# Two-layer mixture-of-experts transformer with linear and causal softmax attention

A Trainium2 kernel in raw Bass, and a series of changes to it. Each change is traced through the code, then its result is given.

The kernel runs 8192 tokens in 16 groups of 512 through linear attention, causal softmax attention and expert layers, with group 0 unrolled and the other 15 in a `Fori` loop on each engine. TensorE does projections, transposes and expert matmuls into eight PSUM banks, with the fp32 operands of the q, k and v projections and expert matmuls split into a high and a low part and three matmuls for each such product. ScalarE evaluates exponentials and SiLU and copies banks out, VectorE does scans, reductions, normalisation and routing, and GpSimd does elementwise products and part of the splits. Buffers mostly have one or two slots, and semaphores counted per group and per unit order each writer against its readers. Inside the vector engine's own stream, `dve.drain()`, a wait on the writer's semaphore, or a wait on another engine that has itself waited for the write separates a write from a dependent read.

## The inputs

The reference program's inputs, by name, type and shape:

~~~text
L0_attn_hidden_states: float32 [32, 256, 128]
L0_attn_w_q: float32 [128, 128]
L0_attn_w_k: float32 [128, 128]
L0_attn_w_v: float32 [128, 128]
L0_attn_w_o: float32 [128, 128]
L0_attn_gate: float32 [16]
L0_attn_memories: float32 [4, 16, 8, 8]
L0_attn_memory_norms: float32 [4, 16, 8]
L0_ffn_router_w: float32 [8, 128]
L0_ffn_expert_bias: float32 [8]
L0_ffn_w1: float32 [8, 256, 128]
L0_ffn_w3: float32 [8, 256, 128]
L0_ffn_w2: float32 [8, 128, 256]
L0_ffn_sw1: float32 [2, 256, 128]
L0_ffn_sw3: float32 [2, 256, 128]
L0_ffn_sw2: float32 [2, 128, 256]
L1_attn_Wq: float32 [128, 1024]
L1_attn_bq: float32 [1024]
L1_attn_Wkv: float32 [128, 256]
L1_attn_bkv: float32 [256]
L1_attn_Wo: float32 [1024, 128]
L1_ffn_gate_w: float32 [32, 128]
L1_ffn_expert_gate: float32 [32, 64, 128]
L1_ffn_expert_up: float32 [32, 64, 128]
L1_ffn_expert_down: float32 [32, 128, 64]
L1_ffn_shared_gate_w: float32 [64, 128]
L1_ffn_shared_up_w: float32 [64, 128]
L1_ffn_shared_down_w: float32 [128, 64]
~~~

## The kernel

This version passes the check below. Parts that the changes do not touch are left out, as marked.

~~~python
import math
from contextlib import ExitStack
import numpy as np
import concourse.bass as bass
from concourse import mybir
F32 = mybir.dt.float32
F32R = mybir.dt.float32r
BF16 = mybir.dt.bfloat16
U32 = mybir.dt.uint32
ALU = mybir.AluOpType
ACT = mybir.ActivationFunctionType
AX = mybir.AxisListType.X
P = 128
BATCH, SEQ, DM = 32, 256, 128
TOKENS = BATCH * SEQ
GT = 512
GROUPS = TOKENS // GT
TILES = GT // P
SEQS = GT // SEQ
L0_HEADS, L0_D, MEMS = 16, 8, 4
L1_HEADS = 8
L0_E, L0_HID, L0_SHARED = 8, 256, 2
L1_E, L1_HID = 32, 64
L1_GROUPS, L1_PER = 8, 4
EPS_DEN, EPS_LN, EPS_TOPK = 1e-6, 1e-5, 1e-12
SCALE = 1.0 / math.sqrt(P)
MASKED = -3.0e38
L0_TILES = (L0_E + L0_SHARED) * L0_HID // P
L1_TILES = L1_E * L1_HID // P + 1
REL = MEMS * L0_HEADS
DEN = REL + L0_HEADS
def wait(eng, sem, value):
    if isinstance(value, int) and value <= 0:
        return
    eng.wait_ge(sem, value)
def snapped(eng, value):
    return value if isinstance(value, int) else eng.to_reg(value)
def last_use(i, n, per, slots):
    if n >= slots:
        return i * per + n - slots + 1
    last = max(m for m in range(per) if m % slots == n % slots)
    return (i - 1) * per + last + 1
def build(nc, xT, w_l0, mem_bd, norms_bd, gate, w_ffn0, w_ffn1, router0, bias0, router1,
          w_l1, wo_l1, b_l1, bv_l1, peT, c_f32, c_tri, c_sel0, c_sel1, out):
    ctx = ExitStack()
    with ctx:
        def sb(name, shape, dt=F32):
            return ctx.enter_context(nc.sbuf_tensor(name, shape, dt))
        def sem(name):
            return ctx.enter_context(nc.semaphore(name))
        bank = [ctx.enter_context(nc.psum_tensor(f"bank{b}", [P, GT], F32)) for b in range(8)]
# ... lines 52 to 82 left out
        def sb0(name, shape, dt=F32):
            return only_l0.enter_context(nc.sbuf_tensor(name, shape, dt))
# ... lines 85 to 94 left out
        with nc.sbuf_tensor("raw", [P, 10, P], F32) as raw, nc.sbuf_tensor("gtmp", [P, 16], F32) as gtmp, \
                nc.Block() as block:
            @block.sync
            def _(sp):
                o = 0
                for dst, w in ((ident[:], P), (headsum[:], L0_HEADS), (blocksum[:], L0_D * P), (reset[:], GT),
                               (iota8[:], 8)):
                    src = c_f32[:, o:o + w]
                    if len(dst.shape) == 3:
                        src = src.rearrange("p (a b) -> p a b", a=dst.shape[1])
                    sp.dma_start(dst, src).then_inc(s_const, 16)
                    o += w
                sp.dma_start(spread[:], c_f32[0:DEN, o:o + (MEMS + 1) * P].rearrange("p (a b) -> p a b", a=MEMS + 1)).then_inc(s_const, 16)
# ... lines 108 to 125 left out
            def _(dve):
# ... lines 127 to 140 left out
                dve.wait_ge(s_const, 16 * 13)
                nc.vector.tensor_copy(ident_bf[:], ident[:]).then_inc(s_cast, 1)
                dve.wait_ge(s_cast, 1)
        def group(i, n=GT):
            return bass.ds(i * n, n)
        class Tail:
            def __init__(self, part, last=False, route=None):
                self.last, self.route = last, route
                self.y_ready = sem(f"{part}_y_ready")
# ... lines 150 to 154 left out
                self.feat_ready = sem(f"{part}_feat_ready")
                self.x_ready = sem(f"{part}_x_ready")
                self.stored = sem(f"{part}_stored")
            def pe_tokens(self, pe, i):
                wait(pe, self.y_ready, i + 1)
                if self.last:
                    wait(pe, self.z_ready, i)
                else:
                    wait(pe, self.x_ready, i)
                for t in range(TILES):
                    last = nc.tensor.transpose(bank[0][:, t * P:(t + 1) * P], y_sb[:, t * P:(t + 1) * P], ident[:])
                last.then_inc(self.tok_ready, 1)
            def pe_features(self, pe, i):
                if self.last:
                    return
                wait(pe, self.z_ready, i + 1)
                for t in range(TILES):
                    last = nc.tensor.transpose(bank[0][:, t * P:(t + 1) * P], z_sb[:, t, :], ident[:])
                last.then_inc(self.feat_ready, 1)
            def dve_stats(self, dve, i):
                dve.wait_ge(s_cast, 1)
                wait(dve, self.rstd_ready, i)
                wait(dve, self.tok_ready, i + 1)
                for t in range(TILES):
                    nc.vector.bn_stats(stats[:, t, :], bank[0][:, t * P:(t + 1) * P])
                dve.drain()
                for t in range(TILES):
                    last = nc.vector.bn_aggr(mv[:, t, :], stats[:, t, :])
                last.then_inc(self.stats_ready, 1)
            def pool_rstd(self, pool, i):
                pool.wait_ge(s_cast, 1)
                wait(pool, self.z_ready, i)
                wait(pool, self.stats_ready, i + 1)
                nc.gpsimd.tensor_scalar(var_eps[:], mv[:, :, 1], EPS_LN, None, ALU.add).then_inc(self.var_ready, 1)
                wait(pool, self.var_ready, i + 1)
                nc.gpsimd.tensor_tensor(rstd[:], var_eps[:], half[:], ALU.pow).then_inc(self.rstd_ready, 1)
            def dve_normalise(self, dve, i):
                if self.last:
                    wait(dve, self.stored, 16 * i)
                else:
                    wait(dve, self.feat_ready, i)
                wait(dve, self.rstd_ready, i + 1)
# ... lines 197 to 200 left out
            def act_resid(self, act, i):
                if self.route:
                    wait(act, self.route.logits_ready, i)
                wait(act, self.feat_ready, i + 1)
                if self.route:
                    nc.scalar.activation(xf[:], bank[0][:], ACT.Copy)
                act.wait_ge(s_cast, 1)
                nc.scalar.activation(resid[:, group(i)], bank[0][:], ACT.Copy).then_inc(self.x_ready, 1)
            def sp_store(self, sp, i):
                wait(sp, self.z_ready, i + 1)
                sp.dma_start(out[group(i), :].rearrange("(t p) f -> p t f", p=P), z_sb[:]).then_inc(self.stored, 16)
        class Split:
            def __init__(self, part):
                self.hi_ready, self.lo_ready = sem(f"{part}_x_hi_ready"), sem(f"{part}_x_lo_ready")
            def act_hi(self, act, i):
                nc.scalar.activation(x_hi[:], resid[:, group(i)], ACT.Copy).then_inc(self.hi_ready, 1)
            def pool_lo(self, pool, i):
                wait(pool, self.hi_ready, i + 1)
                pool.wait_ge(s_cast, 1)
                nc.gpsimd.tensor_tensor(x_lo[:], resid[:, group(i)], x_hi[:].bitcast(F32), ALU.subtract)\
                    .then_inc(self.lo_ready, 1)
        class Stream:
            def __init__(self, part, src, chunk):
                self.src, self.chunk = src, chunk
                self.loaded, self.hi_done, self.split = (sem(f"{part}_chunk_{n}") for n in ("loaded", "hi", "split"))
            def sp_load(self, sp, i):
                wait(sp, self.split, i)
                sp.dma_start(stage[:, 0:self.chunk], self.src[:, group(i, self.chunk)]).then_inc(self.loaded, 16)
            def pool_split(self, pool, i):
                c = self.chunk
                pool.wait_ge(s_cast, 1)
                wait(pool, self.loaded, 16 * i + 16)
                nc.gpsimd.tensor_copy(ffn_hi[:, group(i, c)], stage[:, 0:c]).then_inc(self.hi_done, 1)
                wait(pool, self.hi_done, i + 1)
                pool.wait_ge(s_cast, 1)
                nc.gpsimd.tensor_tensor(ffn_lo[:, group(i, c)], stage[:, 0:c], ffn_hi[:, group(i, c)].bitcast(F32),
                                        ALU.subtract).then_inc(self.split, 1)
        def three_pass(out_, w_hi, w_lo, m_hi, m_lo, start=True, stop=True):
            nc.tensor.matmul(out_, w_hi, m_hi, start=start, stop=False)
            nc.tensor.matmul(out_, w_hi, m_lo, start=False, stop=False)
            return nc.tensor.matmul(out_, w_lo, m_hi, start=False, stop=stop)
        def run(engine, first, rest):
            first(0)
            with engine.Fori(1, GROUPS) as i:
                rest(i)
        class Route:
            def __init__(self, part, e, router):
                self.e, self.router = e, router
                self.logits_ready = sem(f"{part}_logits_ready")
                self.pre_exp, self.exp_done = sem(f"{part}_route_pre_exp"), sem(f"{part}_route_exp")
                self.cw_ready = sem(f"{part}_cw_ready")
                self.part_done = sem(f"{part}_cw_part")
                self.cwT_psum = sem(f"{part}_cwT_psum")
                self.cwT_ready = sem(f"{part}_cwT_ready")
                self.logits = bank[1][:, 0:TILES * e].rearrange("p (t e) -> p t e", e=e)
                self.cwT_p = bank[1][:, GT // 2:GT].bitcast(BF16)
            def pe_logits(self, pe, i, tail):
                wait(pe, self.cwT_ready, i)
                wait(pe, tail.x_ready, i + 1)
                pe.wait_ge(s_cast, 1)
                for t in range(TILES):
                    last = nc.tensor.matmul(self.logits[:, t, :], xf[:, t * P:(t + 1) * P], self.router[:],
                                            start=True, stop=True)
                last.then_inc(self.logits_ready, 1)
            def pool_parts(self, pool, i):
                e = self.e
                pool.wait_ge(s_cast, 1)
                wait(pool, self.cwT_psum, i)
                wait(pool, self.cw_ready, i + 1)
                src = cw[:, :, 0:e]
                for k in range(3):
                    part = cw3[:, :, k * e:(k + 1) * e]
                    nc.gpsimd.tensor_copy(part, src).then_inc(self.part_done, 1)
                    wait(pool, self.part_done, 5 * i + 2 * k + 1)
                    if k < 2:
                        nc.gpsimd.tensor_tensor(rest_w[:, :, 0:e], src, part, ALU.subtract).then_inc(self.part_done, 1)
                        done = snapped(pool, 5 * i + 2 * k + 2)
                        pool.wait_ge(s_cast, 1)
                        wait(pool, self.part_done, done)
                        src = rest_w[:, :, 0:e]
            def pe_transpose(self, pe, i):
                e3 = 3 * self.e
                wait(pe, self.part_done, 5 * i + 5)
                for t in range(TILES):
                    last = nc.tensor.transpose(self.cwT_p[0:e3, t * P:(t + 1) * P], cw3[:, t, 0:e3], ident_bf[:])
                last.then_inc(self.cwT_psum, 1)
            def act_cwT(self, act, i):
                e3 = 3 * self.e
                wait(act, self.cwT_psum, i + 1)
                act.wait_ge(s_cast, 1)
                nc.scalar.activation(cwT[0:e3, group(i)], self.cwT_p[0:e3, :], ACT.Copy).then_inc(self.cwT_ready, 1)
        class RouteTop2(Route):
            def dve_1(self, dve, i):
                wait(dve, self.part_done, 5 * i)
                wait(dve, self.logits_ready, i + 1)
                nc.vector.tensor_tensor(lg[:, :, 0:8], self.logits, bias0_sb[:].unsqueeze(1).broadcast_to([P, TILES, 8]),
# ... lines 297 to 302 left out
                    nc.vector.max_index(idx[:, t, :], top[:, t, :], lg[:, t, 0:8])
                nc.vector.tensor_tensor(pair[:, 0, :], top[:, :, 1], top[:, :, 0], ALU.subtract).then_inc(self.pre_exp, 1)
            def act_exp(self, act, i):
                wait(act, self.pre_exp, i + 1)
                nc.scalar.activation(pair[:, 1, :], pair[:, 0, :], ACT.Exp).then_inc(self.exp_done, 1)
            def dve_2(self, dve, i):
                dve.drain()
                nc.vector.tensor_copy(idxf[:], idx[:])
                dve.drain()
                wait(dve, self.exp_done, i + 1)
                nc.vector.tensor_scalar(pair[:, 2, :], pair[:, 1, :], 1.0, None, ALU.add)
                dve.drain()
                nc.vector.reciprocal(pair[:, 2, :], pair[:, 2, :])
                dve.drain()
                nc.vector.tensor_tensor(pair[:, 3, :], pair[:, 1, :], pair[:, 2, :], ALU.mult)
                io = iota8[:].unsqueeze(1).broadcast_to([P, TILES, 8])
                for k, m in ((0, gmask), (1, gsum)):
                    nc.vector.tensor_tensor(m[:], io, idxf[:, :, k:k + 1].broadcast_to([P, TILES, 8]), ALU.is_equal)
                dve.drain()
                for k, m in ((2, gmask), (3, gsum)):
                    nc.vector.tensor_tensor(m[:], m[:], pair[:, k, :].unsqueeze(2).broadcast_to([P, TILES, 8]), ALU.mult)
                dve.drain()
                nc.vector.tensor_tensor(cw[:, :, 0:8], gmask[:], gsum[:], ALU.add).then_inc(self.cw_ready, 1)
        class RouteGrouped(Route):
            def act_exp(self, act, i):
                wait(act, self.logits_ready, i + 1)
                nc.scalar.activation(lg[:], self.logits, ACT.Exp, scale=-1.0).then_inc(self.exp_done, 1)
# ... lines 330 to 345 left out
            def dve_2(self, dve, i):
                for t in range(TILES):
                    nc.vector.tensor_tensor(eq4[:, t, :, :], iota8[:].unsqueeze(2).broadcast_to([P, 8, 4]),
                                            idxf[:, t, 0:4].unsqueeze(1).broadcast_to([P, 8, 4]), ALU.is_equal)
                dve.drain()
                nc.vector.tensor_reduce(gmask[:], eq4[:], AX, ALU.add)
                dve.drain()
                nc.vector.tensor_tensor(sg[:].rearrange("p t (g k) -> p (t g) k", k=L1_PER),
                                        sg[:].rearrange("p t (g k) -> p (t g) k", k=L1_PER),
                                        gmask[:].rearrange("p t g -> p (t g)").unsqueeze(2)
                                        .broadcast_to([P, TILES * 8, L1_PER]), ALU.mult)
                dve.drain()
                for t in range(TILES):
                    nc.vector.max(top[:, t, :], sg[:, t, :])
                dve.drain()
                for t in range(TILES):
                    nc.vector.match_replace(lg[:, t, :], top[:, t, :], sg[:, t, :], 0.0)
                nc.vector.tensor_reduce(pair[:, 0, :], top[:], AX, ALU.add)
                dve.drain()
                nc.vector.tensor_scalar(pair[:, 0, :], pair[:, 0, :], EPS_TOPK, None, ALU.max)
                nc.vector.tensor_tensor(sg[:], sg[:], lg[:], ALU.subtract)
                dve.drain()
                nc.vector.reciprocal(pair[:, 1, :], pair[:, 0, :])
                dve.drain()
                wait(dve, self.part_done, 5 * i)
                nc.vector.tensor_tensor(cw[:], sg[:], pair[:, 1, :].unsqueeze(2).broadcast_to([P, TILES, L1_E]),
                                        ALU.mult).then_inc(self.cw_ready, 1)
        def attention0():
            s = lambda n: sem(f"a0_{n}")
            route = RouteTop2("a0", L0_E, router0_sb)
            tail, split, stream = Tail("a0", route=route), Split("a0"), Stream("a0", w_ffn0, CH0)
            x_loaded = s("x_loaded")
            k_ready, q_ready, v_ready = s("k_ready"), s("q_ready"), s("v_ready")
            ek_ready, eq_ready = s("exp_k_ready"), s("exp_q_ready")
            sk_ready, sq_ready = s("sk_ready"), s("sq_ready")
            kv_ready, cum_ready = s("kv_ready"), s("cum_ready")
            qk_ready, qkv_ready = s("qk_ready"), s("qkv_ready")
# ... lines 383 to 388 left out
            ORDER = [MEMS, 0, 1, 2, 3]
            with ExitStack() as own:
                def tb(name, shape, dt=F32):
                    return own.enter_context(nc.sbuf_tensor(f"a0_{name}", shape, dt))
# ... lines 393 to 415 left out
                def _(pe):
                    def body(i):
                        wait(pe, split.lo_ready, i + 1)
                        wait(pe, kv_ready, 8 * i - 1)
                        three_pass(ring[0][:], wl0_hi[:, 1, :], wl0_lo[:, 1, :], x_hi[:], x_lo[:]).then_inc(k_ready, 1)
                        wait(pe, kv_ready, 8 * i)
                        three_pass(ring[1][:], wl0_hi[:, 0, :], wl0_lo[:, 0, :], x_hi[:], x_lo[:]).then_inc(q_ready, 1)
                        for e in range(L0_D):
                            if e == 0:
                                wait(pe, sk_ready, i + 1)
                            elif e == 1:
                                wait(pe, sq_ready, i + 1)
                            else:
                                wait(pe, kv_ready, 8 * i + e - 1)
                            three_pass(ring[e % 2][:], wl0_hi[:, 2 + e, :], wl0_lo[:, 2 + e, :], x_hi[:], x_lo[:])\
# ... lines 431 to 434 left out
                                    .then_inc(rel_ready, 1)
                            if e == 4:
                                wait(pe, qk_ready, i + 1)
                                nc.tensor.matmul(denP[REL:DEN, :], headsum[:], qkv[:, 2, :], start=True, stop=True)\
                                    .then_inc(den_ready, 1)
                            if e == 3:
                                pe.wait_ge(s_cast, 1)
                                wait(pe, rs_ready, i + 1)
                                nc.tensor.transpose(rsT, relsum[:], ident[0:REL, 0:REL]).then_inc(rsT_ready, 1)
                        pe.wait_ge(s_cast, 1)
                        wait(pe, w_ready, i + 1)
                        nc.tensor.transpose(wT, wrow[:], ident[0:SEQS, 0:SEQS]).then_inc(wT_ready, 1)
                        wait(pe, r_ready, i + 1)
                        for o, j in enumerate(ORDER):
                            wait(pe, qm_ready, last_use(i, o, 5, 2))
                            nc.tensor.matmul(spreadP[o % 2][:], spread[:, j, :], fac[:], start=True, stop=True)\
# ... lines 451 to 471 left out
                def _(act):
                    def body(i):
                        wait(act, k_ready, i + 1)
                        nc.scalar.activation(ek[:], ring[0][:], ACT.Exp).then_inc(ek_ready, 1)
                        wait(act, q_ready, i + 1)
                        nc.scalar.activation(eq[:], ring[1][:], ACT.Exp).then_inc(eq_ready, 1)
                        wait(act, dlt_ready, i + 1)
                        nc.scalar.activation(erow[:], rowT[:], ACT.Exp, scale=1.0 / SEQ).then_inc(ew_ready, 1)
                        wait(act, wcol_ready, i + 1)
                        wait(act, rec_ready, i + 1)
                        for q in range(SEQS):
                            cols = slice(q * SEQ, (q + 1) * SEQ)
                            last = nc.scalar.activation(fac[:, cols], rec[:, cols], ACT.Copy, scale=wcol[:, q:q + 1])
                        last.then_inc(r_ready, 1)
                        wait(act, acc_ready, 12 * i + 12)
                        nc.scalar.activation(o_sb[:], acc[:], ACT.Copy).then_inc(o_ready, 1)
                        tail.act_resid(act, i)
                        route.act_exp(act, i)
                        route.act_cwT(act, i)
                    def prepare(i):
                        wait(act, x_loaded, 16 * i + 16)
                        act.wait_ge(s_cast, 1)
                        split.act_hi(act, i)
                    prepare(0)
                    body(0)
# ... lines 497 to 501 left out
                def _(dve):
                    def body(i):
                        for e_ready, e_sb, src, dst, done in ((ek_ready, ek, ring[0], kv[:, 2, :], sk_ready),
                                                              (eq_ready, eq, ring[1], sq[:], sq_ready)):
                            wait(dve, e_ready, i + 1)
                            nc.vector.tensor_scalar(e_sb[:], e_sb[:], 1.0, None, ALU.min)
                            dve.drain()
                            if done is sk_ready:
                                wait(dve, cum_ready, 9 * i)
                            else:
                                wait(dve, qkv_ready, 8 * i)
                            nc.vector.scalar_tensor_tensor(out=dst, in0=src[:], scalar=0.0, in1=e_sb[:], op0=ALU.max,
                                                           op1=ALU.add).then_inc(done, 1)
                        wait(dve, sk_ready, i + 1)
                        nc.vector.tensor_tensor_scan(cum[:, L0_D, :], reset[:], kv[:, 2, :], 0.0, ALU.mult, ALU.add)\
                            .then_inc(cum_ready, 1)
                        wait(dve, rel_ready, i + 1)
                        nc.vector.tensor_reduce(relsum[:], denP[0:REL, :].rearrange("p (s n) -> p s n", s=SEQS), AX, ALU.add)\
                            .then_inc(rs_ready, 1)
                        def product(e):
                            wait(dve, cum_ready, 9 * i + e if e >= 2 else 9 * (i - 1) + 8 + e)
                            wait(dve, v_ready, 8 * i + e + 1)
                            nc.vector.tensor_tensor(kv[:, e % 2, :], ring[e % 2][:], kv[:, 2, :], ALU.mult).then_inc(kv_ready, 1)
# ... lines 525 to 559 left out
                        for o in range(5):
                            if o == 0:
                                wait(dve, qkv_ready, 8 * i)
                            else:
                                wait(dve, acc_ready, 12 * i + o - 2 if o >= 3 else 12 * (i - 1) + 4)
                            wait(dve, bc_ready, 5 * i + o + 1)
                            nc.vector.tensor_tensor(sq4[:] if o == 0 else qm[:, (o - 1) % 2, :], spreadP[o % 2][:], sq[:],
# ... lines 567 to 576 left out
                def _(pool):
                    def body(i):
                        wait(pool, den_ready, i)
                        wait(pool, sq_ready, i + 1)
                        wait(pool, cum_ready, 9 * i + 1)
                        nc.gpsimd.tensor_tensor(qkv[:, 2, :], cum[:, L0_D, :], sq[:], ALU.mult).then_inc(qk_ready, 1)
                        stream.pool_split(pool, i)
                        wait(pool, qm_ready, 5 * i + 1)
                        for e in range(L0_D):
                            wait(pool, acc_ready, 12 * i + 4 + e - 1 if e >= 2 else 12 * (i - 1) + 12 - 1 + e)
                            wait(pool, cum_ready, 9 * i + e + 2)
                            nc.gpsimd.tensor_tensor(qkv[:, e % 2, :], cum[:, e, :], sq4[:], ALU.mult).then_inc(qkv_ready, 1)
                        tail.pool_rstd(pool, i)
                        route.pool_parts(pool, i)
                    split.pool_lo(pool, 0)
                    body(0)
                    with pool.Fori(1, GROUPS) as i:
                        split.pool_lo(pool, i)
                        body(i)
        def attention1():
            s = lambda n: sem(f"a1_{n}")
            route = RouteGrouped("a1", L1_E, router1_sb)
            tail, split, stream = Tail("a1", route=route), Split("a1"), Stream("a1", w_ffn1, CH1)
            H, U = L1_HEADS, L1_HEADS * SEQS
            kp_ready, vp_ready, qp_ready = s("k_psum"), s("v_psum"), s("q_psum")
            k_ready, v_ready, q_ready = s("k_ready"), s("v_ready"), s("q_ready")
            sc_ready, nm_ready = s("scores_ready"), s("masked_ready")
            e_ready, r_ready, p_ready = s("exp_ready"), s("recip_ready"), s("probs_ready")
            tr_ready, pt_ready = s("probsT_psum"), s("probsT_ready")
            pv_ready, at_ready, acc_ready = s("pv_ready"), s("attn_ready"), s("acc_ready")
            with ExitStack() as own:
                def tb(name, shape, dt=F32):
                    return own.enter_context(nc.sbuf_tensor(f"a1_{name}", shape, dt))
                kT, vt, qT = tb("kT", [P, GT]), tb("vt", [P, TILES, P]), tb("qT", [P, 2, GT])
                SC = 3 * P
# ... lines 612 to 645 left out
                def _(pe):
                    def body(i):
                        def project_q(h):
# ... lines 649 to 654 left out
                            three_pass(ring[h % 2][:], wl1_hi[:, h, :], wl1_lo[:, h, :], x_hi[:], x_lo[:]).then_inc(qp_ready, 1)
                        wait(pe, split.lo_ready, i + 1)
                        wait(pe, q_ready, H * i - 1)
                        three_pass(ring[0][:], wl1_hi[:, H, :], wl1_lo[:, H, :], x_hi[:], x_lo[:]).then_inc(kp_ready, 1)
# ... lines 659 to 664 left out
                        for h in range(H + 2):
                            if h + 1 < H:
                                project_q(h + 1)
                            if h < H:
                                wait(pe, q_ready, H * i + h + 1)
                                for q in range(SEQS):
# ... lines 671 to 675 left out
                                    nc.tensor.matmul(scP[u % 2][:, P:SC], qT[:, h % 2, o + P:o + SEQ], kT[:, o:o + SEQ],
                                                     start=True, stop=True).then_inc(sc_ready, 1)
                            if 1 <= h <= H:
                                for q in range(SEQS):
# ... lines 680 to 708 left out
                def _(act):
                    def body(i):
                        for h in range(H + 2):
                            if h < H:
                                for q in range(SEQS):
                                    u = SEQS * h + q
                                    wait(act, p_ready, U * i + u - 1)
                                    wait(act, nm_ready, U * i + u + 1)
                                    for b, c in enumerate((slice(0, P), slice(P, SC))):
                                        last = nc.scalar.activation(ex[:, u % 2, c], ms[:, u % 2, c], ACT.Exp, scale=SCALE,
                                                                    bias=nm[:, u % 2, b:b + 1], accum_out=rs[:, u % 2, b:b + 1])
                                    last.then_inc(e_ready, 1)
                            if 1 <= h <= H:
                                for q in range(SEQS):
                                    u = SEQS * (h - 1) + q
                                    if h >= 3:
                                        wait(act, pv_ready, H * i + h - 2)
                                    else:
                                        wait(act, pv_ready, H * (i - 1) + H - 2 + h)
                                    wait(act, tr_ready, U * i + u + 1)
                                    nc.scalar.activation(pT[:, (h - 1) % 2, q, :], trP[:, 0:SC], ACT.Copy).then_inc(pt_ready, 1)
                            if h >= 2:
                                g = h - 2
                                if g == 0:
                                    wait(act, acc_ready, i)
                                wait(act, pv_ready, H * i + g + 1)
                                nc.scalar.activation(at[:, g, :], pvP[:], ACT.Copy).then_inc(at_ready, 1)
                        tail.act_resid(act, i)
                        route.act_exp(act, i)
                        route.act_cwT(act, i)
                    split.act_hi(act, 0)
                    body(0)
                    with act.Fori(1, GROUPS) as i:
                        wait(act, qp_ready, H * i)
                        act.wait_ge(s_cast, 1)
                        split.act_hi(act, i)
                        body(i)
                @block.vector
                def _(dve):
                    def body(i):
                        wait(dve, sc_ready, U * i)
                        wait(dve, kp_ready, i + 1)
                        nc.vector.scalar_tensor_tensor(out=kT[:], in0=ring[0][:], scalar=b_sb[:, H:H + 1], in1=pe_sb[:],
                                                       op0=ALU.add, op1=ALU.add).then_inc(k_ready, 1)
                        wait(dve, pv_ready, H * i)
                        wait(dve, vp_ready, i + 1)
                        nc.vector.tensor_tensor(vt[:], ring[1][:].rearrange("p (t n) -> p t n", t=TILES),
                                                bv_sb[:].unsqueeze(1).broadcast_to([P, TILES, P]), ALU.add).then_inc(v_ready, 1)
                        def evacuate_q(h):
                            wait(dve, sc_ready, U * i + SEQS * (h - 1) if h >= 2 else U * (i - 1) + U - SEQS * (1 - h))
                            wait(dve, qp_ready, H * i + h + 1)
                            nc.vector.scalar_tensor_tensor(out=qT[:, h % 2, :], in0=ring[h % 2][:], scalar=b_sb[:, h:h + 1],
                                                           in1=pe_sb[:], op0=ALU.add, op1=ALU.add).then_inc(q_ready, 1)
                        evacuate_q(0)
                        for h in range(H + 1):
                            if h >= 1:
                                for q in range(SEQS):
                                    u = SEQS * (h - 1) + q
                                    wait(dve, e_ready, U * i + u + 1)
                                    nc.vector.reciprocal(rr[:, u % 2, :], rs[:, u % 2, :]).then_inc(r_ready, 1)
                            if h + 1 < H:
                                evacuate_q(h + 1)
                            if h < H:
                                for q in range(SEQS):
                                    u = SEQS * h + q
                                    read, scored = snapped(dve, U * i + u - 1), snapped(dve, U * i + u + 1)
                                    dve.wait_ge(s_cast, 1)
                                    wait(dve, e_ready, read)
                                    wait(dve, sc_ready, scored)
                                    nc.vector.tensor_tensor_reduce(out=ms[:, u % 2, 0:P], in0=scP[u % 2][:, 0:P], in1=tri[:, 1, :],
                                                                   scale=1.0, scalar=MASKED, op0=ALU.add, op1=ALU.max,
                                                                   accum_out=mx[:, u % 2, 0:1])
                                    nc.vector.tensor_tensor_reduce(out=ms[:, u % 2, P:SC], in0=scP[u % 2][:, P:SC],
                                                                   in1=tri[:].rearrange("p a b -> p (a b)"),
                                                                   scale=1.0, scalar=MASKED, op0=ALU.add, op1=ALU.max,
                                                                   accum_out=mx[:, u % 2, 1:2])
                                    dve.drain()
                                    nc.vector.tensor_scalar(nm[:, u % 2, :], mx[:, u % 2, :], -SCALE, None, ALU.mult)\
                                        .then_inc(nm_ready, 1)
                        wait(dve, tail.tok_ready, i)
                        wait(dve, acc_ready, i + 1)
                        nc.vector.tensor_tensor(y_sb[:], pvP[:], resid[:, group(i)], ALU.add).then_inc(tail.y_ready, 1)
                        tail.dve_stats(dve, i)
                        tail.dve_normalise(dve, i)
                        route.dve_1(dve, i)
                        route.dve_2(dve, i)
                    run(dve, body, body)
                @block.gpsimd
                def _(pool):
                    def body(i):
                        split.pool_lo(pool, i)
                        for u in range(U):
                            wait(pool, tr_ready, U * i + u - 1)
                            wait(pool, r_ready, U * i + u + 1)
                            nc.gpsimd.tensor_tensor(pn[:, u % 2, 0:P], ex[:, u % 2, 0:P],
                                                    rr[:, u % 2, 0:1].broadcast_to([P, P]), ALU.mult)
                            nc.gpsimd.tensor_tensor(pn[:, u % 2, P:SC], ex[:, u % 2, P:SC],
                                                    rr[:, u % 2, 1:2].broadcast_to([P, SC - P]), ALU.mult).then_inc(p_ready, 1)
                            if u == 4:
                                stream.pool_split(pool, i)
                        tail.pool_rstd(pool, i)
                        route.pool_parts(pool, i)
                    run(pool, body, body)
        def experts(part, NT, routed, per_weight, sel, e3, last):
            s = lambda n: sem(f"{part}_{n}")
            tail, split = Tail(part, last=last), Split(part)
            NB = routed // per_weight
            gu_ready, bc_ready = s("gate_up_ready"), s("weight_psum")
            s_ready, bw_ready = s("silu_ready"), s("weight_ready")
            w_ready = s("weighted_ready")
            h_ready, hhi_ready, hlo_ready = s("h_ready"), s("h_hi_ready"), s("h_lo_ready")
            down_ready = s("down_done")
            LAG = 2
            GATE, UP, DOWN = 0, NT * P, 2 * NT * P
            def w(which, base, t):
                return which[:, base + t * P:base + (t + 1) * P]
            def was_broadcast(i, t):
                return t
            with ExitStack() as own:
                def tb(name, shape, dt=F32):
                    return own.enter_context(nc.sbuf_tensor(f"{part}_{name}", shape, dt))
# ... lines 830 to 836 left out
                        def body(i):
                            tail.sp_store(sp, i)
# ... lines 839 to 841 left out
                def _(pe):
# ... lines 843 to 847 left out
                                   start=(t == 0), stop=(t == NT - 1)).then_inc(down_ready, 1)
                    def body(i, prev):
                        wait(pe, split.lo_ready, i + 1)
                        for t in range(NT):
                            if t < routed and t % per_weight == 0:
                                b = t // per_weight
                                read = snapped(pe, NB * i + b)
                                pe.wait_ge(s_cast, 1)
                                wait(pe, bw_ready, read)
                                nc.tensor.matmul(bcP[:], sel[:, b, :], cwT[0:e3, group(i)], start=True, stop=True)\
                                    .then_inc(bc_ready, 1)
                            wait(pe, h_ready, last_use(i, t, NT, 2))
                            three_pass(gP[t % 2][:], w(ffn_hi, GATE, t), w(ffn_lo, GATE, t), x_hi[:], x_lo[:])
                            three_pass(uP[t % 2][:], w(ffn_hi, UP, t), w(ffn_lo, UP, t), x_hi[:], x_lo[:])\
                                .then_inc(gu_ready, 1)
                            if t >= LAG:
                                down(i, t - LAG)
                            if prev is not None and t == 3:
                                tail.pe_tokens(pe, prev)
                            if prev is not None and t == 7:
                                tail.pe_features(pe, prev)
                        for t in range(NT - LAG, NT):
                            down(i, t)
# ... lines 871 to 876 left out
                def _(act):
# ... lines 878 to 881 left out
                    def body(i, prev):
                        for t in range(NT):
                            if t < routed and t % per_weight == 0:
                                b = t // per_weight
                                wait(act, h_ready, NT * i + t - per_weight if b >= 2 else NT * (i - 1) + routed)
                                wait(act, bc_ready, NB * i + b + 1)
                                nc.scalar.activation(bw[:, b % 2, :], bcP[:], ACT.Copy).then_inc(bw_ready, 1)
                            wait(act, h_ready, last_use(i, t, NT, 2))
                            wait(act, gu_ready, NT * i + t + 1)
                            nc.scalar.activation(sl[:, t % 2, :], gP[t % 2][:], ACT.Silu).then_inc(s_ready, 1)
                            if t >= 1:
                                high(i, t - 1)
                            if prev is not None and not last and t == 8:
                                tail.act_resid(act, prev)
                        if prev is None or not isinstance(i, int):
                            pass
                    split.act_hi(act, 0)
                    body(0, None)
                    def prepare(i):
                        wait(act, gu_ready, NT * i)
                        act.wait_ge(s_cast, 1)
                        split.act_hi(act, i)
                        high(i - 1, NT - 1)
# ... lines 905 to 917 left out
                    def body(i, prev):
                        for t in range(NT):
                            wait(dve, hlo_ready, last_use(i, t, NT, 2))
                            wait(dve, gu_ready, NT * i + t + 1)
                            if t < routed:
                                wait(dve, w_ready, routed * i + t + 1)
                            else:
                                wait(dve, s_ready, NT * i + t + 1)
                            nc.vector.tensor_tensor(hh[:, t % 2, :], uP[t % 2][:], (sw if t < routed else sl)[:, t % 2, :],
                                                    ALU.mult).then_inc(h_ready, 1)
                            if t >= 1:
                                low(i, t - 1)
                            if prev is not None and t == 4:
                                tail.dve_stats(dve, prev)
                            if prev is not None and t == 5:
                                tail.dve_normalise(dve, prev)
                        low(i, NT - 1)
                        wait(dve, tail.tok_ready, i)
                        wait(dve, down_ready, NT * i + NT)
                        nc.vector.tensor_tensor(y_sb[:], acc[:], resid[:, group(i)], ALU.add).then_inc(tail.y_ready, 1)
# ... lines 938 to 943 left out
                def _(pool):
                    def body(i, prev):
                        split.pool_lo(pool, i)
                        for t in range(routed):
                            b = t // per_weight
                            wait(pool, h_ready, last_use(i, t, NT, 2) if t >= 2 else NT * (i - 1) + routed)
                            wait(pool, bw_ready, NB * i + b + 1)
                            wait(pool, s_ready, NT * i + t + 1)
                            nc.gpsimd.tensor_tensor(sw[:, t % 2, :], sl[:, t % 2, :], bw[:, b % 2, :], ALU.mult)\
                                .then_inc(w_ready, 1)
                            if prev is not None and t == 4:
                                tail.pool_rstd(pool, prev)
# ... lines 956 to 990 left out
def kernel(**inputs):
# ... lines 992 to 1011 left out
    def up(*ws):
        return np.concatenate([w.reshape(-1, DM).T for w in ws], axis=1)
    def down(*ws):
        rows = np.concatenate([w.swapaxes(1, 2).reshape(-1, DM) for w in ws], axis=0)
        return rows.reshape(-1, P, DM).swapaxes(0, 1).reshape(P, -1)
    def padded(w, axis):
        return np.concatenate([w, np.zeros_like(w)], axis=axis)
# ... lines 1019 to 1033 left out
    for name, x in a.items():
        x = np.ascontiguousarray(x)
        arrays[f"in_{name}"] = x
        args.append(nc.dram_tensor(f"in_{name}", x.shape, mybir.dt.from_np(x.dtype), kind="ExternalInput").ap())
    args.append(nc.dram_tensor("out_x", (TOKENS, DM), F32, kind="ExternalOutput").ap())
# ... lines 1039 to 1042 left out
~~~

## The check

Each version is built for the chip and then run in the instruction-level simulator with its race detector on. The run must end, and the outputs must be finite and agree with the reference within bounds. A version can fail by a data race (a PSUM bank conflict among them), a semaphore race, a deadlock, NaN or inf, wrong values, a read of memory that it has not written, or a refusal by the build. The simulator fills memory that was never written with NaN and refuses most reads of bytes that still belong to an earlier tile.

## Change 1, to the kernel above

~~~diff
--- before.py
+++ after.py
@@ -438,10 +438,8 @@
                                 nc.tensor.matmul(denP[REL:DEN, :], headsum[:], qkv[:, 2, :], start=True, stop=True)\
                                     .then_inc(den_ready, 1)
                             if e == 3:
-                                pe.wait_ge(s_cast, 1)
                                 wait(pe, rs_ready, i + 1)
                                 nc.tensor.transpose(rsT, relsum[:], ident[0:REL, 0:REL]).then_inc(rsT_ready, 1)
-                        pe.wait_ge(s_cast, 1)
                         wait(pe, w_ready, i + 1)
                         nc.tensor.transpose(wT, wrow[:], ident[0:SEQS, 0:SEQS]).then_inc(wT_ready, 1)
                         wait(pe, r_ready, i + 1)
@@ -505,11 +503,12 @@
                                                               (eq_ready, eq, ring[1], sq[:], sq_ready)):
                             wait(dve, e_ready, i + 1)
                             nc.vector.tensor_scalar(e_sb[:], e_sb[:], 1.0, None, ALU.min)
-                            dve.drain()
                             if done is sk_ready:
                                 wait(dve, cum_ready, 9 * i)
                             else:
                                 wait(dve, qkv_ready, 8 * i)
+                            dve.wait_ge(s_cast, 1)
+                            dve.drain()
                             nc.vector.scalar_tensor_tensor(out=dst, in0=src[:], scalar=0.0, in1=e_sb[:], op0=ALU.max,
                                                            op1=ALU.add).then_inc(done, 1)
                         wait(dve, sk_ready, i + 1)
~~~

In attention0 this change removes the two `pe.wait_ge(s_cast, 1)` calls ahead of the `rsT` and `wT` transposes, and moves the vector engine's `dve.drain()` below the `cum_ready`/`qkv_ready` waits, after a new `s_cast` wait. Two things are to be checked: whether `ident` is loaded before those transposes read it, and whether the clamp's write to `e_sb` has landed before `scalar_tensor_tensor` reads it.

`ident` is copied by `nc.vector.tensor_copy(ident_bf[:], ident[:]).then_inc(s_cast, 1)`, which stands behind `dve.wait_ge(s_const, 16 * 13)`. In `pool_lo`, GpSimd passes `pool.wait_ge(s_cast, 1)` before the subtraction that raises `lo_ready`. The tensor body opens with `wait(pe, split.lo_ready, i + 1)`, a wait for 1 in group 0, and both transposes stand later in that body. The chain `s_const`, `s_cast`, `lo_ready` puts the load ahead of both reads, so the deleted waits tested a count already at 1.

The clamp `nc.vector.tensor_scalar(e_sb[:], e_sb[:], 1.0, None, ALU.min)` is followed by the `cum_ready` or `qkv_ready` wait, the `s_cast` wait, `dve.drain()`, and then the read `in1=e_sb[:]`. The vector engine met `s_cast` in its own load block, so the new wait returns. The Trainium skill's page "PSUM — Partial Sum Buffer" states that a drain waits for the engine to go fully idle. No vector instruction comes between drain and read, so the clamp has landed in both passes.

Verdict: it passes the check.

Result: the version passed the check.

## Change 2, on top of change 1

~~~diff
--- before.py
+++ after.py
@@ -507,8 +507,6 @@
                                 wait(dve, cum_ready, 9 * i)
                             else:
                                 wait(dve, qkv_ready, 8 * i)
-                            dve.wait_ge(s_cast, 1)
-                            dve.drain()
                             nc.vector.scalar_tensor_tensor(out=dst, in0=src[:], scalar=0.0, in1=e_sb[:], op0=ALU.max,
                                                            op1=ALU.add).then_inc(done, 1)
                         wait(dve, sk_ready, i + 1)
~~~

In attention0's vector body this change deletes the `dve.wait_ge(s_cast, 1)` and `dve.drain()` that stood between the in-place clamp of `e_sb` and the `scalar_tensor_tensor`. Two things are to be checked: whether the earlier readers of `kv[:, 2, :]` and `sq` have finished before `dst` is overwritten, and whether the clamped `e_sb` has landed before `scalar_tensor_tensor` reads it.

`kv[:, 2, :]` and `sq` are each rewritten once per group, behind `wait(dve, cum_ready, 9 * i)` and `wait(dve, qkv_ready, 8 * i)`, and both lines remain. GpSimd raises `qkv_ready` eight times a group, once per `e`, so `8 * i` counts every such product of earlier groups. In group 0 both values are the int 0, `wait` returns without issuing anything, and there is no earlier group whose readers could be disturbed.

In that group's first pass `e_sb` is `ek`. After `ek_ready` reaches 1, the clamp rewrites `ek` in place and carries no `then_inc`. With the `cum_ready` wait skipped, the very next vector instruction is `scalar_tensor_tensor`, which reads `ek` as `in1=e_sb[:]`. Neither a wait nor a drain lies between the two. The Trainium skill's page "VectorE: DVE Perf Modes" says that issue order does not make such a read safe and reports stale data on the chip. The read of `ek` therefore races the clamp's write in group 0. The `eq` pass has the same gap and is reached afterwards.

Verdict: it fails with a data race.

Result: the version failed with a data race.

~~~text
RaceCondition: Single-core race (core 0)
READ(a0_ek) without proper synchronization with prior op WRITE(a0_ek) which is DVE instruction #11, but this READ is only synchronized with DVE instructions through #10.
Prior Instruction I-494 : DVE TensorScalarPtr wait:S[a0_exp_k_ready]>=1 out=[dt.float32@a0_ek_set:[[512, 128], [1, 512]]] in=[dt.float32@a0_ek_set:[[512, 128], [1, 512]], 1] op0=AluOpType.min reverse0=False op1=AluOpType.bypass reverse1=False apply_transpose=False is_tensor_scalar_addr=False is_scalar_tensor_tensor=False is_tensor_tensor_scan=False negate_second_output=False 
[cut]
~~~

## Change 3, on top of change 1

~~~diff
--- before.py
+++ after.py
@@ -33,8 +33,6 @@
     if isinstance(value, int) and value <= 0:
         return
     eng.wait_ge(sem, value)
-def snapped(eng, value):
-    return value if isinstance(value, int) else eng.to_reg(value)
 def last_use(i, n, per, slots):
     if n >= slots:
         return i * per + n - slots + 1
@@ -172,9 +170,9 @@
                     last = nc.tensor.transpose(bank[0][:, t * P:(t + 1) * P], z_sb[:, t, :], ident[:])
                 last.then_inc(self.feat_ready, 1)
             def dve_stats(self, dve, i):
-                dve.wait_ge(s_cast, 1)
                 wait(dve, self.rstd_ready, i)
                 wait(dve, self.tok_ready, i + 1)
+                dve.wait_ge(s_cast, 1)
                 for t in range(TILES):
                     nc.vector.bn_stats(stats[:, t, :], bank[0][:, t * P:(t + 1) * P])
                 dve.drain()
@@ -182,9 +180,9 @@
                     last = nc.vector.bn_aggr(mv[:, t, :], stats[:, t, :])
                 last.then_inc(self.stats_ready, 1)
             def pool_rstd(self, pool, i):
-                pool.wait_ge(s_cast, 1)
                 wait(pool, self.z_ready, i)
                 wait(pool, self.stats_ready, i + 1)
+                pool.wait_ge(s_cast, 1)
                 nc.gpsimd.tensor_scalar(var_eps[:], mv[:, :, 1], EPS_LN, None, ALU.add).then_inc(self.var_ready, 1)
                 wait(pool, self.var_ready, i + 1)
                 nc.gpsimd.tensor_tensor(rstd[:], var_eps[:], half[:], ALU.pow).then_inc(self.rstd_ready, 1)
@@ -228,8 +226,8 @@
                 sp.dma_start(stage[:, 0:self.chunk], self.src[:, group(i, self.chunk)]).then_inc(self.loaded, 16)
             def pool_split(self, pool, i):
                 c = self.chunk
+                wait(pool, self.loaded, 16 * i + 16)
                 pool.wait_ge(s_cast, 1)
-                wait(pool, self.loaded, 16 * i + 16)
                 nc.gpsimd.tensor_copy(ffn_hi[:, group(i, c)], stage[:, 0:c]).then_inc(self.hi_done, 1)
                 wait(pool, self.hi_done, i + 1)
                 pool.wait_ge(s_cast, 1)
@@ -264,9 +262,9 @@
                 last.then_inc(self.logits_ready, 1)
             def pool_parts(self, pool, i):
                 e = self.e
-                pool.wait_ge(s_cast, 1)
                 wait(pool, self.cwT_psum, i)
                 wait(pool, self.cw_ready, i + 1)
+                pool.wait_ge(s_cast, 1)
                 src = cw[:, :, 0:e]
                 for k in range(3):
                     part = cw3[:, :, k * e:(k + 1) * e]
@@ -274,10 +272,9 @@
                     wait(pool, self.part_done, 5 * i + 2 * k + 1)
                     if k < 2:
                         nc.gpsimd.tensor_tensor(rest_w[:, :, 0:e], src, part, ALU.subtract).then_inc(self.part_done, 1)
-                        done = snapped(pool, 5 * i + 2 * k + 2)
+                        wait(pool, self.part_done, 5 * i + 2 * k + 2)
+                        src = rest_w[:, :, 0:e]
                         pool.wait_ge(s_cast, 1)
-                        wait(pool, self.part_done, done)
-                        src = rest_w[:, :, 0:e]
             def pe_transpose(self, pe, i):
                 e3 = 3 * self.e
                 wait(pe, self.part_done, 5 * i + 5)
@@ -770,10 +767,9 @@
                             if h < H:
                                 for q in range(SEQS):
                                     u = SEQS * h + q
-                                    read, scored = snapped(dve, U * i + u - 1), snapped(dve, U * i + u + 1)
+                                    wait(dve, e_ready, U * i + u - 1)
+                                    wait(dve, sc_ready, U * i + u + 1)
                                     dve.wait_ge(s_cast, 1)
-                                    wait(dve, e_ready, read)
-                                    wait(dve, sc_ready, scored)
                                     nc.vector.tensor_tensor_reduce(out=ms[:, u % 2, 0:P], in0=scP[u % 2][:, 0:P], in1=tri[:, 1, :],
                                                                    scale=1.0, scalar=MASKED, op0=ALU.add, op1=ALU.max,
                                                                    accum_out=mx[:, u % 2, 0:1])
@@ -850,9 +846,7 @@
                         for t in range(NT):
                             if t < routed and t % per_weight == 0:
                                 b = t // per_weight
-                                read = snapped(pe, NB * i + b)
-                                pe.wait_ge(s_cast, 1)
-                                wait(pe, bw_ready, read)
+                                wait(pe, bw_ready, NB * i + b)
                                 nc.tensor.matmul(bcP[:], sel[:, b, :], cwT[0:e3, group(i)], start=True, stop=True)\
                                     .then_inc(bc_ready, 1)
                             wait(pe, h_ready, last_use(i, t, NT, 2))
~~~

This change deletes `snapped`, passes expressions of `i` straight to the waits, places several `s_cast` waits after their neighbours, and drops the one before the `bw_ready` wait. Two things are to be checked: whether attention1's `e_ready` and `sc_ready` waits hold until `ms` may be overwritten and `scP` read, and whether the `bw_ready` wait holds the matmul until `bcP` has been read.

`U` is 16, and ScalarE raises `e_ready` once per unit, on the second exponential that reads `ms[:, u % 2, c]`. With two slots, unit `u` overwrites unit `u - 2`, and `U * i + u - 1` counts the units through `u - 2`. TensorE raises `sc_ready` once per unit on the matmul into `scP[u % 2][:, P:SC]`, and `U * i + u + 1` includes unit `u`. For `i` = 1 and `u` = 0 the values are 15 and 17. The reciprocal's `wait(dve, e_ready, U * i + u + 1)` already passes such an expression. Both waits precede the first `tensor_tensor_reduce`, so both holds stand.

`bcP` is one tile, and ScalarE's copy out of it raises `bw_ready` once per `b`, `NB` times a group. Waiting for `NB * i + b` counts every earlier copy. The dropped `s_cast` wait is covered by `wait(pe, split.lo_ready, i + 1)`, since `pool_lo` raises that only behind its own `s_cast` wait. In `pool_parts` the waits ask for 2 and 4 in group 0, the subtractions' own increments.

Verdict: it passes the check.

Result: the version passed the check.

## Change 4, on top of change 3

~~~diff
--- before.py
+++ after.py
@@ -33,6 +33,8 @@
     if isinstance(value, int) and value <= 0:
         return
     eng.wait_ge(sem, value)
+def snapped(eng, value):
+    return value if isinstance(value, int) else eng.to_reg(value)
 def last_use(i, n, per, slots):
     if n >= slots:
         return i * per + n - slots + 1
@@ -170,9 +172,9 @@
                     last = nc.tensor.transpose(bank[0][:, t * P:(t + 1) * P], z_sb[:, t, :], ident[:])
                 last.then_inc(self.feat_ready, 1)
             def dve_stats(self, dve, i):
+                dve.wait_ge(s_cast, 1)
                 wait(dve, self.rstd_ready, i)
                 wait(dve, self.tok_ready, i + 1)
-                dve.wait_ge(s_cast, 1)
                 for t in range(TILES):
                     nc.vector.bn_stats(stats[:, t, :], bank[0][:, t * P:(t + 1) * P])
                 dve.drain()
@@ -180,9 +182,9 @@
                     last = nc.vector.bn_aggr(mv[:, t, :], stats[:, t, :])
                 last.then_inc(self.stats_ready, 1)
             def pool_rstd(self, pool, i):
+                pool.wait_ge(s_cast, 1)
                 wait(pool, self.z_ready, i)
                 wait(pool, self.stats_ready, i + 1)
-                pool.wait_ge(s_cast, 1)
                 nc.gpsimd.tensor_scalar(var_eps[:], mv[:, :, 1], EPS_LN, None, ALU.add).then_inc(self.var_ready, 1)
                 wait(pool, self.var_ready, i + 1)
                 nc.gpsimd.tensor_tensor(rstd[:], var_eps[:], half[:], ALU.pow).then_inc(self.rstd_ready, 1)
@@ -226,8 +228,8 @@
                 sp.dma_start(stage[:, 0:self.chunk], self.src[:, group(i, self.chunk)]).then_inc(self.loaded, 16)
             def pool_split(self, pool, i):
                 c = self.chunk
+                pool.wait_ge(s_cast, 1)
                 wait(pool, self.loaded, 16 * i + 16)
-                pool.wait_ge(s_cast, 1)
                 nc.gpsimd.tensor_copy(ffn_hi[:, group(i, c)], stage[:, 0:c]).then_inc(self.hi_done, 1)
                 wait(pool, self.hi_done, i + 1)
                 pool.wait_ge(s_cast, 1)
@@ -262,9 +264,9 @@
                 last.then_inc(self.logits_ready, 1)
             def pool_parts(self, pool, i):
                 e = self.e
+                pool.wait_ge(s_cast, 1)
                 wait(pool, self.cwT_psum, i)
                 wait(pool, self.cw_ready, i + 1)
-                pool.wait_ge(s_cast, 1)
                 src = cw[:, :, 0:e]
                 for k in range(3):
                     part = cw3[:, :, k * e:(k + 1) * e]
@@ -272,9 +274,10 @@
                     wait(pool, self.part_done, 5 * i + 2 * k + 1)
                     if k < 2:
                         nc.gpsimd.tensor_tensor(rest_w[:, :, 0:e], src, part, ALU.subtract).then_inc(self.part_done, 1)
-                        wait(pool, self.part_done, 5 * i + 2 * k + 2)
+                        done = snapped(pool, 5 * i + 2 * k + 2)
+                        pool.wait_ge(s_cast, 1)
+                        wait(pool, self.part_done, done)
                         src = rest_w[:, :, 0:e]
-                        pool.wait_ge(s_cast, 1)
             def pe_transpose(self, pe, i):
                 e3 = 3 * self.e
                 wait(pe, self.part_done, 5 * i + 5)
@@ -303,9 +306,7 @@
                 wait(act, self.pre_exp, i + 1)
                 nc.scalar.activation(pair[:, 1, :], pair[:, 0, :], ACT.Exp).then_inc(self.exp_done, 1)
             def dve_2(self, dve, i):
-                dve.drain()
                 nc.vector.tensor_copy(idxf[:], idx[:])
-                dve.drain()
                 wait(dve, self.exp_done, i + 1)
                 nc.vector.tensor_scalar(pair[:, 2, :], pair[:, 1, :], 1.0, None, ALU.add)
                 dve.drain()
@@ -363,14 +364,15 @@
                 nc.vector.tensor_tensor(sg[:], sg[:], lg[:], ALU.subtract)
                 dve.drain()
                 nc.vector.reciprocal(pair[:, 1, :], pair[:, 0, :])
-                dve.drain()
                 wait(dve, self.part_done, 5 * i)
+                dve.wait_ge(s_cast, 1)
+                dve.drain()
                 nc.vector.tensor_tensor(cw[:], sg[:], pair[:, 1, :].unsqueeze(2).broadcast_to([P, TILES, L1_E]),
                                         ALU.mult).then_inc(self.cw_ready, 1)
         def attention0():
             s = lambda n: sem(f"a0_{n}")
+            tail, split, stream = Tail("a0"), Split("a0"), Stream("a0", w_ffn0, CH0)
             route = RouteTop2("a0", L0_E, router0_sb)
-            tail, split, stream = Tail("a0", route=route), Split("a0"), Stream("a0", w_ffn0, CH0)
             x_loaded = s("x_loaded")
             k_ready, q_ready, v_ready = s("k_ready"), s("q_ready"), s("v_ready")
             ek_ready, eq_ready = s("exp_k_ready"), s("exp_q_ready")
@@ -435,8 +437,10 @@
                                 nc.tensor.matmul(denP[REL:DEN, :], headsum[:], qkv[:, 2, :], start=True, stop=True)\
                                     .then_inc(den_ready, 1)
                             if e == 3:
+                                pe.wait_ge(s_cast, 1)
                                 wait(pe, rs_ready, i + 1)
                                 nc.tensor.transpose(rsT, relsum[:], ident[0:REL, 0:REL]).then_inc(rsT_ready, 1)
+                        pe.wait_ge(s_cast, 1)
                         wait(pe, w_ready, i + 1)
                         nc.tensor.transpose(wT, wrow[:], ident[0:SEQS, 0:SEQS]).then_inc(wT_ready, 1)
                         wait(pe, r_ready, i + 1)
@@ -500,6 +504,7 @@
                                                               (eq_ready, eq, ring[1], sq[:], sq_ready)):
                             wait(dve, e_ready, i + 1)
                             nc.vector.tensor_scalar(e_sb[:], e_sb[:], 1.0, None, ALU.min)
+                            dve.drain()
                             if done is sk_ready:
                                 wait(dve, cum_ready, 9 * i)
                             else:
@@ -591,8 +596,8 @@
                         body(i)
         def attention1():
             s = lambda n: sem(f"a1_{n}")
+            tail, split, stream = Tail("a1"), Split("a1"), Stream("a1", w_ffn1, CH1)
             route = RouteGrouped("a1", L1_E, router1_sb)
-            tail, split, stream = Tail("a1", route=route), Split("a1"), Stream("a1", w_ffn1, CH1)
             H, U = L1_HEADS, L1_HEADS * SEQS
             kp_ready, vp_ready, qp_ready = s("k_psum"), s("v_psum"), s("q_psum")
             k_ready, v_ready, q_ready = s("k_ready"), s("v_ready"), s("q_ready")
@@ -806,7 +811,7 @@
                     run(pool, body, body)
         def experts(part, NT, routed, per_weight, sel, e3, last):
             s = lambda n: sem(f"{part}_{n}")
-            tail, split = Tail(part, last=last), Split(part)
+            tail, split = Tail(part, last), Split(part)
             NB = routed // per_weight
             gu_ready, bc_ready = s("gate_up_ready"), s("weight_psum")
             s_ready, bw_ready = s("silu_ready"), s("weight_ready")
~~~

This change restores `snapped` for `pool_parts`, reorders `s_cast` waits, removes two drains from `RouteTop2.dve_2`, adds or moves others, and builds both attention `Tail` objects without `route`. Two things are to be checked: whether `idx` has landed before `RouteTop2.dve_2` copies it into `idxf`, and whether `xf` holds the current group's features when `pe_logits` reads it.

In `dve_1` the `max_index` calls write `idx`, and a `tensor_tensor` into `pair[:, 0, :]` follows. `dve_2` now opens with `nc.vector.tensor_copy(idxf[:], idx[:])`, with no drain in front and the `exp_done` wait behind it. Nothing there shows that `idx` is complete, which is one fault. It is met second, because `dve_1` computes only behind `wait(dve, self.logits_ready, i + 1)` and `pe_logits` raises that count.

`xf` is filled by `nc.scalar.activation(xf[:], bank[0][:], ACT.Copy)` in `act_resid`, under `if self.route:`. `Tail("a0")` leaves `route` at `None`. In group 0 ScalarE passes `feat_ready` at 1, skips that line, writes `resid` and raises `x_ready` to 1.

In `pe_logits` the `cwT_ready` value is 0 and returns, `x_ready` and `s_cast` stand at 1, and the first matmul takes `xf[:, 0:128]`. No earlier group of attention0 exists that could have filled those bytes. The simulator refuses a read of `xf` as memory never written. `Tail("a1")` loses the same line.

Verdict: it reads memory that it has not written, or goes out of bounds.

Result: the version read memory that it had not written, or went out of bounds.

~~~text
RuntimeError: Attempt to read data for sbuf tensor xf (id: 38) accessed memory that's uninitialized
~~~

## Change 5, to the kernel above

~~~diff
--- before.py
+++ after.py
@@ -34,7 +34,7 @@
         return
     eng.wait_ge(sem, value)
 def snapped(eng, value):
-    return value if isinstance(value, int) else eng.to_reg(value)
+    return value if isinstance(value, int) else eng.snap(value)
 def last_use(i, n, per, slots):
     if n >= slots:
         return i * per + n - slots + 1
@@ -306,9 +306,7 @@
                 wait(act, self.pre_exp, i + 1)
                 nc.scalar.activation(pair[:, 1, :], pair[:, 0, :], ACT.Exp).then_inc(self.exp_done, 1)
             def dve_2(self, dve, i):
-                dve.drain()
                 nc.vector.tensor_copy(idxf[:], idx[:])
-                dve.drain()
                 wait(dve, self.exp_done, i + 1)
                 nc.vector.tensor_scalar(pair[:, 2, :], pair[:, 1, :], 1.0, None, ALU.add)
                 dve.drain()
~~~

This change makes `snapped` call `eng.snap` instead of `eng.to_reg`, and removes the drains before and after the copy of `idx` into `idxf` in `RouteTop2.dve_2`. Two things are to be checked: whether `snapped` hands each wait a value the build accepts and that matches the current `i`, and whether `max_index` has finished writing `idx` before `tensor_copy` reads it.

`snapped` returns an int untouched, and group 0 is traced with `i` as the int 0, so `eng.snap` is not reached there. In later groups the callers pass expressions such as `5 * i + 2 * k + 2` inside the trip that waits on them, and `snap` is the call that makes a register a value. `done` is 2 and 4 in group 0, the counts that the two subtractions bring `part_done` to. The waits keep their meaning.

In `dve_1` four `max_index` calls write `idx`, none with an increment; a subtraction into `pair[:, 0, :]` then raises `pre_exp`. `dve_2` now starts with the copy that reads all of `idx`. The answer to `pre_exp` returns through `wait(dve, self.exp_done, i + 1)`, which stands after the copy. In these two methods no completion is established from the first `max_index` to that read, so `idx` is raced in attention0's group 0. The Trainium skill's page "VectorE: DVE Perf Modes" measured that one intervening vector instruction removes the stale read, and the subtraction is one, so the breach is of the detector's rule.

Verdict: it fails with a data race.

Result: the version failed with a data race.

~~~text
RaceCondition: Single-core race (core 0)
READ(idx) without proper synchronization with prior op WRITE(idx) which is DVE instruction #65, but this READ is only synchronized with DVE instructions through #64.
Prior Instruction I-603 : DVE MaxIndex out=[dt.uint32@idx_set:[[32, 128], [1, 8]]] in=[dt.float32@top_set:[[32, 128], [1, 8]], dt.float32@lg_set:[[128, 128], [1, 8]]] 
Current Instruction I-608 : DVE TensorCopy out=[dt.float32@idxf_set:[[32, 128], [1, 32]]] in=[dt.uint32@idx_set:[[32, 128], [1, 32]]] 
~~~

## Change 6, to the kernel above

~~~diff
--- before.py
+++ after.py
@@ -771,10 +771,9 @@
                             if h < H:
                                 for q in range(SEQS):
                                     u = SEQS * h + q
-                                    read, scored = snapped(dve, U * i + u - 1), snapped(dve, U * i + u + 1)
                                     dve.wait_ge(s_cast, 1)
-                                    wait(dve, e_ready, read)
-                                    wait(dve, sc_ready, scored)
+                                    wait(dve, e_ready, U * i + u - 1)
+                                    wait(dve, sc_ready, U * i + u + 1)
                                     nc.vector.tensor_tensor_reduce(out=ms[:, u % 2, 0:P], in0=scP[u % 2][:, 0:P], in1=tri[:, 1, :],
                                                                    scale=1.0, scalar=MASKED, op0=ALU.add, op1=ALU.max,
                                                                    accum_out=mx[:, u % 2, 0:1])
@@ -851,9 +850,8 @@
                         for t in range(NT):
                             if t < routed and t % per_weight == 0:
                                 b = t // per_weight
-                                read = snapped(pe, NB * i + b)
                                 pe.wait_ge(s_cast, 1)
-                                wait(pe, bw_ready, read)
+                                wait(pe, bw_ready, NB * i + b)
                                 nc.tensor.matmul(bcP[:], sel[:, b, :], cwT[0:e3, group(i)], start=True, stop=True)\
                                     .then_inc(bc_ready, 1)
                             wait(pe, h_ready, last_use(i, t, NT, 2))
~~~

This change removes the `snapped` calls in attention1's vector body and experts' tensor body, so the waits after `s_cast` take expressions of `i` directly. Two things are to be checked: whether the `e_ready` and `sc_ready` waits compare with the current iteration's counts before `ms` is written and `scP` read, and whether the `bw_ready` wait does so before `bcP` is overwritten.

`U` is 8 * 2 = 16 and `ms` has two slots. ScalarE raises `e_ready` once per unit, on the later of the two exponentials that read the slot. Unit `u` reuses the slot of unit `u - 2`, and `U * i + u - 1` is the count after that unit: 15 for `i` = 1, `u` = 0, and 16 for `u` = 1. TensorE raises `sc_ready` once per unit, so `U * i + u + 1`, 17 and 18 there, includes the scores being read. Both expressions are formed from `i` within the trip, the form that `wait(act, p_ready, U * i + u - 1)` already takes. The `s_cast` wait ahead of them compares with the constant 1 and does not alter `i`. Each wait holds for its own group.

`bcP` is written by one matmul per `b` and read by ScalarE's copy, which raises `bw_ready` `NB` times a group. The wait for `NB * i + b` stands directly ahead of the matmul and counts all copies of earlier groups and the first `b` of this one. At `i` = 0, `b` = 0 it is the int 0 and returns, where no earlier copy is owed. The previous contents have been read before each overwrite.

Verdict: it passes the check.

Result: the version passed the check.

## Change 7, to the kernel above

~~~diff
--- before.py
+++ after.py
@@ -510,6 +510,8 @@
                                 wait(dve, cum_ready, 9 * i)
                             else:
                                 wait(dve, qkv_ready, 8 * i)
+                            dve.wait_ge(s_cast, 1)
+                            dve.drain()
                             nc.vector.scalar_tensor_tensor(out=dst, in0=src[:], scalar=0.0, in1=e_sb[:], op0=ALU.max,
                                                            op1=ALU.add).then_inc(done, 1)
                         wait(dve, sk_ready, i + 1)
@@ -595,8 +597,8 @@
                         body(i)
         def attention1():
             s = lambda n: sem(f"a1_{n}")
+            tail, split, stream = Tail("a1"), Split("a1"), Stream("a1", w_ffn1, CH1)
             route = RouteGrouped("a1", L1_E, router1_sb)
-            tail, split, stream = Tail("a1", route=route), Split("a1"), Stream("a1", w_ffn1, CH1)
             H, U = L1_HEADS, L1_HEADS * SEQS
             kp_ready, vp_ready, qp_ready = s("k_psum"), s("v_psum"), s("q_psum")
             k_ready, v_ready, q_ready = s("k_ready"), s("v_ready"), s("q_ready")
~~~

This change adds an `s_cast` wait and a second drain before attention0's `scalar_tensor_tensor`, and in attention1 constructs `Tail` before `route` and without passing it. Two things are to be checked: whether `xf` holds attention1's current group when `pe_logits` reads it, and whether the added `s_cast` wait in attention0 can always be satisfied when the vector engine reaches it.

In `act_resid`, `nc.scalar.activation(xf[:], bank[0][:], ACT.Copy)` runs only under `if self.route:`, and `Tail("a1")` leaves `route` at `None`. In each attention1 group ScalarE writes `resid` and raises `x_ready` to `i + 1`. `wait(pe, tail.x_ready, i + 1)` then passes, although `xf` was not refreshed.

attention0 still builds `Tail("a0", route=route)`, so ScalarE filled `xf` in each of its 16 groups and the last fill is group 15. The memory is written and finite, so `pe_logits` reads it without refusal. All 16 attention1 groups thus take logits from the same 512 layer-0 tokens. `RouteGrouped.act_exp` reads these logits, the routing builds `cw` from them, and `act_cwT` stores them as the expert weights in `cwT`.

The added wait in attention0 asks for `s_cast` at 1. The vector engine itself raised it in the load block and passed `dve.wait_ge(s_cast, 1)` there, so it returns at once. The first drain remains, and the second only waits for idle again. Layer 1's tokens get expert weights computed from stale layer-0 features, and `out` carries wrong values.

Verdict: it gives wrong values.

Result: the version gave wrong values.

~~~text
output 0 (32, 256, 128): relative error 4.044e-01 (under 2e-2 is asked for); farthest at (0, 189, 5): -2.188286304473877 for 1.090164065361023
~~~
